# A change to a kernel

A Trainium2 kernel in raw Bass. Each change is traced through the code before it is run; then its result is given, and at the end why.

## The kernel

This version passes the check below. Parts that the changes do not touch are left out, as marked.

~~~python
from contextlib import ExitStack
import itertools
import numpy as np
import concourse.bass as bass
from concourse import mybir
ALU = mybir.AluOpType
ACT = mybir.ActivationFunctionType
AX_X = mybir.AxisListType.X
F32 = mybir.dt.float32
F32R = mybir.dt.float32r
BF16 = mybir.dt.bfloat16
U32 = mybir.dt.uint32
P = 128
D = 128
NB, S = 8, 512
NT = S // P
H, HD = 16, 8
E0, K0, I0 = 32, 8, 64
NP = E0 // 2
NPS = NP + 1
E1, I1 = 8, 512
HC = I1 // P
NJ = E1 * HC
# ... lines 24 to 26 left out
NPART = 3
GQ = D // HD
QK_ROWS = 6 * HD
GATE0, UP0, DOWN0, WR0 = 0, NPS, 2 * NPS, 3 * NPS
# ... lines 31 to 34 left out
BG, BU, BDS, BR0, B1, B2, BR1 = 0, NPS, 2 * NPS, 2 * NPS + 1, 2 * NPS + 2, 2 * NPS + 2 + NJ, 2 * NPS + 2 + NJ + E1
NBIAS = BR1 + 1
C_ID, C_NEG, C_NEGT, C_SEL0, C_SEL1 = 0, P, 2 * P, 3 * P, 3 * P + NP * P
NCONST = C_SEL1 + E1 * P
C_OSEL = NCONST
NCONST_ALL = C_OSEL + 4 * (HD + 1)
# ... lines 41 to 46 stand in the diff
LOAD1 = NW1 * P // (NW1_LOADS * NB)
VC = HD + 1
QUAD = 4
NQ = H // QUAD
NBLK = S // 32
ONE = 1
ROUND = 16
DOWNS = ("down0", "down1", "down2")
TAIL = {
# ... lines 56 to 66 left out
    ("ffn1", "attn1"): ((0, "pe", "pv_last"), (0, "dve", "half"), (0, "dve", "fin"), (3, "act", "aT_hi"),
                        (3, "dve", "aT_lo"), (5, "pe", "proj"), (7, "dve", "y_norm"), (8, "pool", "y_rstd"), (10, "dve", "y_scale"), (11, "pool", "y_add")),
}
# ... lines 70 to 82 stand in the diff
    "attn0": (None, 4, 4, 5, 6, 6, 7, 8, 8),
    "ffn1": (14, 17, 17, 18, 19, 19, 20, 21, 21),
# ... lines 85 to 91 stand in the diff
NS1 = NQ * NT
# ... lines 93 to 111 left out
class Steps:
    def __init__(self, sem, per):
        self.sem, self.per = sem, per
    def begin(self, visit):
        self.base, self.k = visit * self.per, 0
    def mark(self, ins):
        ins.then_inc(self.sem, 1)
        self.k += 1
        return self.base + self.k
    def end(self):
        assert self.k == self.per, (self.k, self.per)
# ... lines 123 to 126 left out
        def sb(name, shape, dt, stack=part):
            return alloc(name, shape, dt, stack)
# ... lines 129 to 136 left out
        self.attn = sb(which + "_attn", [P, NBLK, PC], F32)
# ... lines 138 to 148 left out
def build(nc, x_in, w0, w1, wa, biases, bd3, rows, consts, out, scratch, mixed):
    nc.disable_value_cache = True
    ctx = ExitStack()
    with ctx:
        def sb(name, shape, dt, stack=ctx):
            return stack.enter_context(nc.sbuf_tensor(name, shape, dt))
        def sem(name):
            return ctx.enter_context(nc.semaphore(name))
        x = sb("x", [P, NB * NT, D], F32)
        wa_hi, wa_lo = sb("wa_hi", [P, 2, 4, P], F32R), sb("wa_lo", [P, 2, 4, P], F32R)
        bias = sb("bias", [P, NBIAS], F32)
# ... lines 160 to 167 stand in the diff
        stats, mv = sb("stats", [P, NT, 6], F32), sb("mv", [P, NT, 2], F32)
        ve, rstd = sb("ve", [P, NT], F32), sb("rstd", [P, NT], F32)
        y_stats, y_mv = sb("y_stats", [P, NT, 6], F32), sb("y_mv", [P, NT, 2], F32)
# ... lines 171 to 177 stand in the diff
        m8 = sb("m8", [P, NT, 8], F32)
        i8 = sb("i8", [P, NT, 8], U32)
# ... lines 180 to 186 stand in the diff
        w0_hi, w0_lo = sb("w0_hi", [P, NW0, P], F32R), sb("w0_lo", [P, NW0, P], F32R)
        aT_mix = mixed_sb
        with ExitStack() as part:
            mem0 = AttnMemory("attn0", sb, part)
# ... lines 191 to 205 stand in the diff
        with ExitStack() as part:
            probs = sb("probs", [P, PRING, QUAD, S], F32, part)
# ... lines 208 to 214 stand in the diff
        w_in = [sem(f"w_in{i}") for i in range(4)]
        w_hi_done, w_lo_done = sem("w_hi_done"), sem("w_lo_done")
        w1_in, w1_hi_done, w1_lo_done = sem("w1_in"), sem("w1_hi_done"), sem("w1_lo_done")
        const_ready, pool_init = sem("const_ready"), sem("pool_init")
        ln_steps = Steps(sem("ln_steps"), 13)
# ... lines 220 to 237 stand in the diff
        init0, init1 = Steps(sem("init0_steps"), 3), Steps(sem("init1_steps"), 3)
        s_ready, k_zeroed, mx_zeroed = sem("s_ready"), sem("k_zeroed"), sem("mx_zeroed")
        s_used, neg_max = sem("s_used"), Steps(sem("neg_max_steps"), 2)
        q_ps, q_full = sem("q_ps"), sem("q_full")
        st_ready, p0_full, p0_masked, pv0_done = map(sem, ("st_ready", "p0_full", "p0_masked", "pv0_done"))
        s1_ps, p1_ready, pv1_done = sem("s1_ps"), [sem(f"p1_ready{j}") for j in range(QUAD)], sem("pv1_done")
        o_turned, eps_added, rden_ready, attn_ready = map(sem, ("o_turned", "eps_added", "rden_ready", "attn_ready"))
# ... lines 245 to 249 left out
        loads = []
        for src, hi, lo, n in ((w0, w0_hi, w0_lo, NW0 * P), (wa, wa_hi, wa_lo, 8 * P)):
            hif = hi.rearrange("p a b -> p (a b)") if len(hi.shape) == 3 else hi.rearrange("p a b c -> p (a b c)")
            lof = lo.rearrange("p a b -> p (a b)") if len(lo.shape) == 3 else lo.rearrange("p a b c -> p (a b c)")
# ... lines 254 to 261 stand in the diff
            def __init__(self, s, c):
                self.s, self.c, self.kind = s, c, STAGES[s]
                fixed = isinstance(c, int)
                self.first, self.last = fixed and c == 0, fixed and c == NB - 1
                self.very_first = self.first and s == 0
                self.causal = self.kind == "attn0"
                self.layer = 0 if self.causal else 1
                self.mem = {"attn0": mem0, "attn1": mem1}.get(self.kind)
                self.next_kind = STAGES[s + 1] if s + 1 < len(STAGES) else ""
                self.g_positive = not (self.first and STAGES[:s].count(self.kind) == 0)
            def stages_before(self, kind):
                return sum(a[:len(kind)] == kind for a in STAGES[:self.s])
            @property
            def G(self):
                return self.s * NB + self.c
            @property
            def g(self):
                return self.stages_before(self.kind) * NB + self.c
            @property
            def gf(self):
                return self.stages_before("ffn") * NB + (self.c if self.kind[:3] == "ffn" else 0)
            @property
            def ga(self):
                return self.stages_before("attn") * NB + self.c
            @property
            def parity(self):
                return self.c % 2
            @property
            def half(self):
                return 0 if self.kind[:4] == "attn" else self.parity
            def before(self):
                if self.first:
                    return Chunk(self.s - 1, NB - 1) if self.s else None
                return Chunk(self.s, self.c - 1)
            def after(self):
                if self.last:
                    return Chunk(self.s + 1, 0) if self.s + 1 < len(STAGES) else None
                return Chunk(self.s, self.c + 1)
        def settle(eng):
            if eng.engine not in passed:
                passed[eng.engine] = sem(f"passed{len(passed)}")
            eng.sem_inc(passed[eng.engine], 1)
        def products(eng, o, w_hi_, w_lo_, v_hi, v_lo, start=True, stop=True, **kw):
            eng.matmul(o, w_hi_, v_hi, start=start, stop=False, **kw)
            eng.matmul(o, w_hi_, v_lo, start=False, stop=False, **kw)
            return eng.matmul(o, w_lo_, v_hi, start=False, stop=stop, **kw)
        def reader(i, ring, n):
            if i >= ring:
                return i - ring + 1
            return max(r for r in range(n) if r % ring == i) + 1 - n
        def slot_steps(table, who, slot):
            return [step for at, engine, step in table if engine == who and at == slot]
        def prep_table(body_kind, kind, behind=""):
# ... lines 315 to 321 left out
        def run(eng, who, prep, tail_, main, between=None):
# ... lines 323 to 347 left out
        def xs_of(ch):
# ... lines 349 to 358 stand in the diff
            return 32 * (ch.ga + 1) + 48 * (ch.g + 1 if ch.causal else NB)
# ... lines 360 to 378 left out
        def pe_prep(eng, step, ch):
            w_hi_, w_lo_, blk, ne = (w0_hi, w0_lo, WR0, E0) if ch.kind == "ffn0" else (w1_hi, w1_lo, WR1, E1)
            if step == "turn":
                eng.wait_ge(ln_steps.sem, ch.G * 13 + 13)
                after_attn = ch.first and ch.s and STAGES[ch.s - 1][:4] == "attn"
                if ch.kind[:4] == "attn" and not ch.first or after_attn:
                    eng.wait_ge(v_ready, ch.stages_before("attn") * NB if after_attn else ch.ga)
                    if ch.kind == "attn0" and ch.before().first:
                        eng.wait_ge(x_done, ONE + ch.G - 1)
# ... lines 388 to 394 stand in the diff
            if step == "logits":
                eng.wait_ge(xnT_lo_ready, ch.G + 1)
                if ch.s == FIRST1 and ch.first:
                    eng.wait_ge(w1_lo_done, ONE + 1)
                products(eng, bank7[:, :], w_hi_[:, blk, :], w_lo_[:, blk, :],
                         xnT_hi[:, ch.half, :], xnT_lo[:, ch.half, :]).then_inc(lgT_ps, 1)
            if step == "lg":
                eng.wait_ge(lgT_ready, ch.gf + 1)
                settle(eng)
                for t in range(NT):
                    ins = eng.transpose(bank7[:, t * ne:(t + 1) * ne], lgT[0:ne, t * P:(t + 1) * P], ident[0:ne, 0:ne])
                ins.then_inc(lg_ps, 1)
            if step == "wT":
# ... lines 408 to 414 stand in the diff
            if step in ("k", "v"):
                eng.wait_ge(lo_cut, 2 * ch.ga + "qkv".index(step))
# ... lines 417 to 420 left out
            if step == "v":
                for t in range(NT):
                    ts = slice(t * P, (t + 1) * P)
                    ins = products(eng, bank7[:, ts], xnT_hi[:, ch.half, ts], xnT_lo[:, ch.half, ts],
                                   wa_hi[:, ch.layer, 2, :], wa_lo[:, ch.layer, 2, :])
                ins.then_inc(proj_ps, 1)
        def down0(eng, ch, p):
            eng.wait_ge(hi_ready, ch.g * NPS + p + 1)
# ... lines 429 to 440 stand in the diff
                eng.wait_ge(lo1p_ready, ROUND + ch.g * (NJ // 2) + j // 2 + 1)
# ... lines 442 to 447 left out
            ybank = bank[5 if e % 2 == 0 else 3]
# ... lines 449 to 478 left out
        def pe_tail(eng, step, ch):
# ... lines 480 to 485 left out
            if step == "y_tok":
                if ch.kind == "ffn0":
                    eng.wait_ge(yT_ready, ch.g + 1)
                else:
                    eng.wait_ge(acc_ready, ROUND + ch.g * E1 + E1)
# ... lines 491 to 502 stand in the diff
            if step == "pv_2":
                pv0(eng, ch, NQ - 1, 2)
            if step == "proj":
# ... lines 506 to 513 left out
                for t in range(NT):
                    ts = slice(t * P, (t + 1) * P)
                    ins = products(eng, tail_bank(ch)[:, ts], mem.aT_hi[:, ts], mem.aT_lo[:, ts],
                                   wa_hi[:, ch.layer, WO, :], wa_lo[:, ch.layer, WO, :])
# ... lines 518 to 544 stand in the diff
                        ins = eng.matmul(bank6[:, e:e + 1], w[:, DOWN1 + k, :].bitcast(F32), bias[:, B1 + k:B1 + k + 1],
                                         start=(i == 0), stop=(i == HC - 1))
                ins.then_inc(b2_ps, 1)
                eng.wait_ge(silu_ready, ROUND + ch.gf * NPS)
                eng.wait_ge(prod_ready, ROUND + ch.gf * NPS)
                eng.wait_ge(hid_ready, ROUND + ch.gf * NPS)
            behind = reader(j, 3, NJ) - 1
# ... lines 552 to 564 stand in the diff
            which = Q_FILLS[fill][0]
            return range(QUAD) if which is None else (2 * which, 2 * which + 1)
# ... lines 567 to 649 left out
        def act_prep(eng, step, ch):
            ne, br = (E0, BR0) if ch.kind == "ffn0" else (E1, BR1)
            if step == "hi":
                eng.wait_ge(xnT_ps, ONE + ch.G + 1)
                eng.activation(xnT_hi[:, ch.half, :], bank7[:, :], ACT.Copy).then_inc(xnT_hi_ready, 1)
            if step == "lgT":
                eng.wait_ge(lgT_ps, ch.gf + 1)
                eng.activation(lgT[0:ne, :], bank7[0:ne, :], ACT.Identity, bias=bias[0:ne, br:br + 1]).then_inc(lgT_ready, 1)
            if step == "aff":
                eng.wait_ge(lg_ps, ch.gf + 1)
                src = bank7[:, 0:NT * ne].rearrange("p (t e) -> p t e", e=ne)
                eng.activation(aff[:, :, 0:ne], src, ACT.Sigmoid if ch.kind == "ffn0" else ACT.Copy).then_inc(aff_ready, 1)
            if step == "exp" and ch.kind == "ffn1":
                eng.wait_ge(mx_ready, ch.g + 1)
# ... lines 664 to 670 stand in the diff
                eng.activation(ch.mem.parts[:, i, 0, :], bank7[:, :], ACT.Copy, scale=SCALE if i == 0 else 1.0).then_inc(hi_cut, 1)
            if step == "v_out":
                eng.wait_ge(proj_ps, 3 * ch.ga + 3)
                eng.wait_ge(v_put, NQ * ch.ga)
                eng.activation(ch.mem.v_tok[:, :, :, :, :].rearrange("p t q h d -> p (t q h d)"), bank7[:, :], ACT.Copy).then_inc(v_ready, 1)
# ... lines 676 to 682 stand in the diff
                    eng.wait_ge(mix_in, 16 * (ch.g + 1))
                    eng.wait_ge(attn_ready, 2 * ch.ga + (2 if ch.last else 3))
                else:
                    eng.wait_ge(aT_ready, ch.ga + 1)
                eng.activation(mem.aT_hi[:, :], (mixed_sb if ch.causal else mem.aT)[:, :], ACT.Copy).then_inc(aT_hi_ready, 1)
        def act_ffn0(eng, ch, p):
# ... lines 689 to 698 stand in the diff
                i = W1_AT.index(p)
                eng.wait_ge(w1_in, 16 * (NW1_LOADS * ch.c + i + 1))
                eng.activation(w1_hif[:, bass.ds((NW1_LOADS * ch.c + i) * LOAD1, LOAD1)], stage_w1[:, :], ACT.Copy).then_inc(w1_hi_done, 1)
            if p == NPS - 1:
                hi_part(p)
        def act_ffn1(eng, ch, j):
# ... lines 705 to 715 stand in the diff
                eng.wait_ge(lo1p_ready, ROUND + ch.g * half + reader(i, NHID, half))
                eng.activation(hid[:, i % NHID, :], bank[j % 3][:, :], ACT.Relu, bias=bias[:, B1 + j:B1 + j + 1]).then_inc(hid1_ready, 1)
# ... lines 718 to 790 left out
        def route0(eng, ch, part):
# ... lines 792 to 809 left out
            if part == "d":
                v = st.mark(eng.tensor_tensor(sel[:, :, :], sel[:, :, :], aff[:, :, :], ALU.not_equal))
                eng.wait_ge(st.sem, v)
# ... lines 813 to 830 stand in the diff
            st = top1
            r, w, bc = sel[:, :, 0:E1], wgt[:, :, 0:E1], over_experts
# ... lines 833 to 858 left out
            if part == "d":
                eng.wait_ge(e_ready, ch.g + 1)
                v = st.mark(eng.tensor_reduce(den[:, 0, :], w, AX_X, ALU.add))
                eng.wait_ge(st.sem, v)
# ... lines 863 to 883 stand in the diff
                eng.sem_inc(acc_ready, 1)
# ... lines 885 to 907 stand in the diff
        def dve_ffn1(eng, ch, j):
# ... lines 909 to 1007 left out
        def dve_tail(eng, step, ch):
            if step == "combine":
                combine(eng, ch, E1 - 1)
# ... lines 1011 to 1017 stand in the diff
# ... lines 1018 to 1100 left out
        def mask(eng, ch, n):
# ... lines 1102 to 1108 left out
            eng.affine_select(tile, tile, pattern=[[0, 2 if fill < 2 else 4], [1, P]], compare_op=ALU.is_ge, fill=0.0,
                              base=0, channel_multiplier=-1).then_inc(p0_masked, 1)
        def pool_main(eng, ch, slot):
            if ch.kind == "ffn0":
# ... lines 1113 to 1115 left out
                if ch.s == FIRST1 - 1 and p in W1_AT:
                    i = W1_AT.index(p)
                    cols = bass.ds((NW1_LOADS * ch.c + i) * LOAD1, LOAD1)
# ... lines 1119 to 1125 stand in the diff
                if j % 2 == 0:
# ... lines 1127 to 1157 left out
        def heads_out(eng, ch):
            eng.wait_ge(aT_ready, ch.ga + 1)
            settle(eng)
            heads = mixed[bass.ds(ch.ga, 1), :, :].rearrange("g (a j d) s -> g j a d s", j=QUAD, d=HD)[0]
            for j in range(QUAD):
                eng.dma_start(heads[j], ch.mem.aT[PC * j:PC * (j + 1), :]).then_inc(perm_out, 16)
        def heads_back(eng, ch):
            eng.wait_ge(perm_out, 64 * (ch.ga + 1))
            settle(eng)
            eng.wait_ge(aT_lo_ready, ch.ga)
# ... lines 1168 to 1184 stand in the diff
                    read_stacks(eng, after, 0)
                if before.kind == "attn0":
# ... lines 1187 to 1191 left out
                if not ch.last:
                    for g in range(2, NQ):
                        read_stacks(eng, after, g)
            elif after is not None and after.kind[:4] == "attn":
# ... lines 1196 to 1209 stand in the diff
            for n, (src, _, _, cols) in enumerate(loads):
                if n >= 4:
                    eng.wait_ge(w_lo_done, n - 3)
                if n < len(loads) - 1:
                    eng.dma_start(stage_w[:, n % 4, 0:cols], src).then_inc(w_in[n % 4], 16)
                else:
                    eng.dma_start(stage_w[:, n % 4, 0:cols - P], src[:, 0:cols - P]).then_inc(w_in[n % 4], 16)
# ... lines 1217 to 1222 stand in the diff
                    dma_body(eng, s, c)
                dma_body(eng, s, NB - 1)
# ... lines 1225 to 1230 left out
        def _(eng):
            for counts in (lo_ready, lo1p_ready):
                eng.sem_inc(counts, ROUND)
# ... lines 1234 to 1252 stand in the diff
                elif ch.kind == "ffn1":
# ... lines 1254 to 1260 left out
        def _(eng):
            for counts in (x_done, w1_lo_done):
                eng.sem_inc(counts, ONE)
# ... lines 1264 to 1279 stand in the diff
            for n, (_, hi, lo, cols) in enumerate(loads):
                eng.wait_ge(w_hi_done, n + 1)
# ... lines 1282 to 1287 stand in the diff
                    st = init1
                    st.begin(0)
# ... lines 1290 to 1315 left out
        def _(eng):
            for counts in (xnT_ps,):
                eng.sem_inc(counts, ONE)
# ... lines 1319 to 1325 stand in the diff
                elif ch.kind == "ffn1":
# ... lines 1327 to 1340 left out
    w1 = np.concatenate([
        pad(f["L1_ffn_Wr"], P), cols(f["L1_ffn_W1"]), f["L1_ffn_W2"].reshape(NJ, P, D).transpose(1, 0, 2).reshape(P, -1)], 1)
# ... lines 1343 to 1348 left out
    bd3 = np.tile(f["L0_ffn_bd"], (NPART, 1))
    rows = np.tile(np.stack([f["L0_attn_bo"], f["L1_attn_b_out"], f["L1_attn_gamma"], f["L1_attn_beta"]])[None], (P, 1, 1))
    r = np.arange(P)
    consts = np.zeros((P, NCONST_ALL), np.float32)
# ... lines 1353 to 1358 left out
    for part in range(NPART):
# ... lines 1360 to 1376 left out
    scratch = nc.dram_tensor("parts_dram", (2 * NB, 2, H, QK_ROWS, S), BF16, kind="Internal").ap()
# ... lines 1378 to 1382 left out
~~~

## The check

Each version is built for the chip and then run in the instruction-level simulator with its race detector on. The run must end, and the outputs must be finite and agree with the reference within bounds. A version can fail by a data race, a semaphore race, a deadlock, NaN or inf, wrong values, a read of memory that it has not written, or a refusal by the build. The simulator fills memory that was never written with NaN and refuses most reads of bytes that still belong to an earlier tile. The race detector takes semaphore waits and drains, with what follows from them, as order. Queue order serves between TensorE's matmuls and transposes, except in the row-tile case below; on another engine it does not order a compute instruction's write after an earlier compute instruction's read, whatever the distance. It also counts as data races, when nothing orders them, two engines on one PSUM bank and 32-partition quadrant, reads included; two matmuls from different row tiles of one tiling mode into one bank and quadrant; and two Pool instructions in which different Q7 cores both read or both write the same 16 partitions, the cores being counted from each operand's start partition. A wait on an engine's compute instruction covers its earlier compute instructions. Most reads of SBUF or PSUM bytes last written under another tensor's name are refused, padding included.

## Change 1, to the kernel above

~~~diff
--- before.py
+++ after.py
@@ -41,6 +41,8 @@
 STAGES = ("ffn0", "attn0", "ffn0", "ffn1", "attn1", "ffn1")
 FIRST1 = 3
 LAG = 3
+NWB = 4
+NGATE = 3
 NH0, NH1 = 5, 4
 NHID = 3
 NW1_LOADS = 4
@@ -70,13 +72,13 @@
 QKV_STEPS = (("pool", "keep"), ("pe", "q"), ("act", "q_hi"), ("dve", "q_lo"), ("pe", "k"), ("act", "k_hi"), ("dve", "k_lo"), ("pe", "v"), ("act", "v_out"))
 NORM_STEPS = (("dve", "ln_a"), ("dve", "ln_b"), ("pool", "rstd"), ("dve", "xn_a"), ("dve", "xn_b"), ("pe", "turn"), ("act", "hi"), ("dve", "lo"))
 ROUTE_STEPS = (("pe", "logits"), ("act", "lgT"), ("pe", "lg"), ("act", "aff"), ("dve", "top_a"), ("dve", "top_b"), ("dve", "top_c"),
-               ("act", "exp"), ("dve", "top_d"), ("dve", "top_e"), ("pe", "wT"), ("act", "wT_out"))
+               ("act", "exp"), ("dve", "top_d"), ("pe", "wT"), ("act", "wT_out"))
 PREP = {
-    "ffn0": ((0, 1, 2, 3, 4, 6, 6, 7), (8, 8, 9, 9, 10, 11, 12, 12, 13, 14, 16, 16)),
-    "ffn0 after attn0": ((6, 6, 7, 9, 9, 10, 10, 10), (11, 11, 12, 12, 13, 13, 13, 14, 15, 15, 16, 16)),
-    "attn0": ((0, 0, 0, 1, 1, 2, 2, 3), (5, 5, 6, 6, 7, 7, 7, 8, 9, 9, 11, 11)),
-    "ffn1": ((4, 5, 6, 8, 9, 12, 12, 14), (16, 16, 18, 18, 19, 20, 21, 23, 24, 25, 28, 28)),
-    "attn1": ((0, 0, 1, 2, 2, 3, 3, 3), (8, 8, 9, 9, 10, 10, 10, 11, 12, 12, 13, 13)),
+    "ffn0": ((0, 0, 1, 2, 3, 4, 4, 5), (6, 6, 7, 7, 8, 9, 10, 10, 11, 12, 12)),
+    "ffn0 after attn0": ((4, 4, 5, 8, 8, 10, 10, 11), (12, 12, 13, 13, 13, 13, 14, 14, 14, 15, 15)),
+    "attn0": ((0, 0, 0, 1, 1, 2, 2, 3), (5, 5, 6, 6, 7, 7, 7, 8, 9, 11, 11)),
+    "ffn1": ((4, 5, 6, 8, 9, 12, 12, 14), (16, 16, 18, 18, 19, 20, 21, 23, 24, 26, 26)),
+    "attn1": ((0, 0, 1, 2, 2, 3, 3, 3), (8, 8, 9, 9, 10, 10, 10, 11, 12, 13, 13)),
 }
 QKV_AT = {
     "ffn0": (None, 11, 11, 11, 12, 12, 12, 13, 14),
@@ -85,7 +87,9 @@
     "attn1": (11, 4, 4, 4, 5, 5, 5, 7, 7),
 }
 FIRST_PUT = {"ffn0": 16, "ffn1": 25}
-W1_AT = (10, 12, 14, 16)
+W1_AT = (5, 8, 11, 14)
+W1_BEFORE = (4, 9, 12, 15)
+HEADS_AT = (5, 7)
 PC = 32
 NROW = 3
 PRING = 3
@@ -160,8 +164,7 @@
         row = sb("row", [P, 4, D], F32)
         ident_r = sb("ident", [P, P], F32R)
         ident = ident_r[:, :].bitcast(F32)
-        cbf = sb("cbf", [P, NCONST], BF16)
-        bd_parts = sb("bd_parts", [96, NPART, D], BF16)
+        cbf = sb("cbf", [P, C_SEL0], BF16)
         xn = sb("xn", [P, NT, D], F32)
         mixed_sb = sb("mixed_sb", [P, S], F32)
         xnT_hi, xnT_lo = sb("xnT_hi", [P, 2, S], F32R), sb("xnT_lo", [P, 2, S], F32R)
@@ -171,7 +174,7 @@
         rden = sb("rden", [P, 2, NBLK, 2], F32)
         y_ve, y_rstd = sb("y_ve", [P, NT], F32), sb("y_rstd", [P, NT], F32)
         mhalf = sb("mhalf", [P, NT], F32)
-        wT = sb("wT", [96, 2, S], BF16)
+        wT = sb("wT", [E0, S], F32)
         yT = sb("yT", [P, S], F32)
         lgT = sb("lgT", [E0, S], F32)
         aff, sel, wgt = (sb(n, [P, NT, E0], F32) for n in ("aff", "sel", "wgt"))
@@ -180,7 +183,6 @@
         i8f = sel[:, :, E1:2 * E1]
         iota8 = sb("iota8", [P, NT, 8], F32)
         den = sb("den", [P, 2, NT], F32)
-        wparts = sb("wparts", [P, NT, NPART * E0], BF16)
         nb1, b2f = sb("nb1", [P, NJ], F32), sb("b2f", [P, E1], F32)
         with ExitStack() as part:
             mem1 = AttnMemory("attn1", sb, part)
@@ -191,15 +193,17 @@
         w1_hi, w1_lo = sb("w1_hi", [P, NW1, P], F32R), sb("w1_lo", [P, NW1, P], F32R)
         with ExitStack() as part:
             stage_w = sb("stage_w", [P, 4, LOAD], F32, part)
-            stage_c = sb("stage_c", [P, NCONST_ALL], F32, part)
-            stage_bd = sb("stage_bd", [96, 2, D], F32, part)
+            stage_c = sb("stage_c", [P, C_SEL0], F32, part)
+            stage_bd = sb("stage_bd", [96, D], F32, part)
         with ExitStack() as part:
-            gate = sb("gate", [P, 2, S], F32, part)
             prod = sb("prod", [P, 2, S], F32, part)
             hid = sb("hid", [P, NHID, S], F32, part)
             h_hi, h_lo = sb("h_hi", [P, NH0, S], F32R, part), sb("h_lo", [P, NH0, S], F32R, part)
+            gate = sb("gate", [P, S], F32, part)
+            wb = sb("wb", [P, NWB, S], F32, part)
+            hs = sb("hs", [P, S], F32, part)
             stage_w1 = sb("stage_w1", [P, LOAD1], F32, part)
-        rb, zed = gate, prod
+        zed = prod
         with ExitStack() as part:
             probs0 = sb("probs0", [P, NF, 2, S], F32, part)
             mx = sb("mx", [P, NT, P], F32R, part)
@@ -208,7 +212,6 @@
         pair = [ctx.enter_context(nc.psum_tensor(f"pair{i}", [P, 2, S], F32)) for i in range(NPAIR)]
         bank6, bank7 = (ctx.enter_context(nc.psum_tensor(f"bank{i}", [P, S], F32)) for i in (6, 7))
         bank = [pair[i // 2][:, i % 2, :] for i in range(2 * NPAIR)] + [bank6, bank7]
-        bank7h = bank7[:, :].bitcast(BF16)
         identb = cbf[:, C_ID:C_ID + P]
         neg = cbf[:, C_NEG:C_NEG + P]
         x_in_sem, small_in = sem("x_in_sem"), sem("small_in")
@@ -220,18 +223,20 @@
         rstd_ready, xnT_ps, xnT_hi_ready, xnT_lo_ready = map(sem, ("rstd_ready", "xnT_ps", "xnT_hi_ready", "xnT_lo_ready"))
         lgT_ps, lgT_ready, lg_ps, aff_ready, wT_ps, wT_ready = map(sem, (
             "lgT_ps", "lgT_ready", "lg_ps", "aff_ready", "wT_ps", "wT_ready"))
-        top0 = Steps(sem("top0_steps"), 18)
-        top1 = Steps(sem("top1_steps"), 22)
+        top0 = Steps(sem("top0_steps"), 14)
+        top1 = Steps(sem("top1_steps"), 18)
         mx_ready, e_ready = sem("mask_ready"), sem("exp_ready")
-        g_ready, u_ready, wb_ready = sem("g_ready"), sem("u_ready"), sem("wb_ready")
+        g_ready, u_ready = sem("g_ready"), sem("u_ready")
+        w_out, wb_in, hs_in, hs_zeroed = sem("w_out"), [sem(f"wb_in{i}") for i in range(NWB)], sem("hs_in"), sem("hs_zeroed")
+        bd_hi_done, bd_lo_done = sem("bd_hi_done"), sem("bd_lo_done")
         silu_ready, prod_ready, hid_ready = sem("silu_ready"), sem("prod_ready"), sem("hid_ready")
         hi_ready, lo_ready, h_used = sem("hi_ready"), sem("lo_ready"), sem("h_used")
-        y_ps, yT_ready, y_tok = sem("y_ps"), sem("yT_ready"), sem("y_tok")
+        yT_ready, y_tok = sem("yT_ready"), sem("y_tok")
         x_done = sem("x_done")
         u1_ready, hid1_ready, hi1a_ready, hi1v_ready, lo1p_ready, lo1v_ready, h1_used = map(sem, (
             "u1_ready", "hid1_ready", "hi1a_ready", "hi1v_ready", "lo1p_ready", "lo1v_ready", "h1_used"))
         b2_ps, b2_folded = sem("b2_ps"), sem("b2_folded")
-        rb_ps, rb_ready, ze_ready, acc_ready = map(sem, ("rb_ps", "rb_ready", "ze_ready", "acc_ready"))
+        ze_ready, acc_ready = map(sem, ("ze_ready", "acc_ready"))
         proj_ps, hi_cut, lo_cut, v_ready = map(sem, ("proj_ps", "hi_cut", "lo_cut", "v_ready"))
         v_put, zeroed = sem("v_put"), sem("zeroed")
         scr_w, st_in = sem("scratch_written"), [sem(f"stack_in{g}") for g in range(NQ)]
@@ -254,8 +259,10 @@
             for a in range(0, n, LOAD):
                 b = min(n, a + LOAD)
                 loads.append((src[:, a:b], hif[:, a:b], lof[:, a:b], b - a))
-        stacks = scratch.rearrange("g i h r s -> (g i h r s)").bitcast(F32).rearrange(
-            "(n i h r s) -> n i h r s", i=2, h=H, r=PC, s=S)[0]
+        areas = scratch.rearrange("g i h r s -> (g i h r s)").bitcast(F32).rearrange(
+            "(n i h r s) -> n i h r s", i=2, h=H, r=PC, s=S)
+        stacks, weights = areas[0], areas[1].rearrange("i h r s -> (i h) r s")
+        bd_rows = slice(I0, I0 + E0)
         w1_hif, w1_lof = (w.rearrange("p a b -> p (a b)") for w in (w1_hi, w1_lo))
         passed = {}
         class Chunk:
@@ -349,10 +356,12 @@
             return x[:, bass.ds(ch.c * NT, NT), :]
         def tail_bank(ch):
             return bank[4] if ch.kind == "attn1" and not ch.last else bank7
-        def y_bank(ch):
-            return bank7 if ch.kind == "ffn0" else bank6
-        def weight_bank(p):
-            return bank[4] if p % 2 == 0 else bank6
+        def gate_bank(p):
+            return bank[(0, 1, 4)[p % NGATE]]
+        def weights_in(ch, i):
+            uses = NP // NWB * 2 * ch.stages_before("ffn0") * NB + E1 // NWB * ch.stages_before("ffn1") * NB
+            mine, each = (NP // NWB, 2) if ch.kind == "ffn0" else (E1 // NWB, 1)
+            return wb_in[i % NWB], 16 * (uses + each * (mine * ch.c + i // NWB + 1))
         def row_of(i):
             return row[:, i, :].unsqueeze(1).broadcast_to([P, NT, D])
         def stacks_in(ch):
@@ -388,7 +397,9 @@
                     elif ch.kind == "attn0" or after_attn and STAGES[ch.s - 1] == "attn0":
                         eng.wait_ge(x_done, ONE + ch.G - 2)
                 elif not ch.very_first:
-                    eng.wait_ge(x_done, ONE + ch.G - 1)
+                    eng.wait_ge(wT_ready, ch.gf if ch.kind[:3] == "ffn" else ch.stages_before("ffn") * NB)
+                    if not ch.first and ch.before().first and ch.s and STAGES[ch.s - 1][:4] == "attn":
+                        eng.wait_ge(x_done, ONE + ch.G - 1)
                 for t in range(NT):
                     ins = eng.transpose(bank7[:, t * P:(t + 1) * P], xn[:, t, :], ident[:, :])
                 ins.then_inc(xnT_ps, 1)
@@ -408,7 +419,7 @@
                 st = top0 if ch.kind == "ffn0" else top1
                 eng.wait_ge(st.sem, ch.g * st.per + st.per)
                 for t in range(NT):
-                    ins = eng.transpose(bank7h[0:NPART * ne, t * P:(t + 1) * P], wparts[:, t, 0:NPART * ne], identb)
+                    ins = eng.transpose(bank7[0:ne, t * P:(t + 1) * P], wgt[:, t, 0:ne], ident[:, :])
                 ins.then_inc(wT_ps, 1)
             if step == "q":
                 eng.wait_ge(xnT_lo_ready, ch.G + 1)
@@ -429,12 +440,9 @@
             eng.wait_ge(lo_ready, ROUND + ch.g * NPS + p + 1)
             if p == 0 and ch.g_positive:
                 eng.wait_ge(yT_ready, ch.g)
-            products(eng, bank[5][:, :], w0_hi[:, DOWN0 + p, :], w0_lo[:, DOWN0 + p, :],
-                     h_hi[:, p % NH0, :], h_lo[:, p % NH0, :], start=(p == 0), stop=False).then_inc(h_used, 1)
-            if p == NPS - 1:
-                for j in range(NPART):
-                    ins = eng.matmul(bank[5][:, :], bd_parts[:, j, :], wT[:, ch.parity, :], start=False, stop=(j == NPART - 1))
-                ins.then_inc(y_ps, 1)
+            ins = products(eng, bank[5][:, :], w0_hi[:, DOWN0 + p, :], w0_lo[:, DOWN0 + p, :],
+                           h_hi[:, p % NH0, :], h_lo[:, p % NH0, :], start=(p == 0), stop=(p == NPS - 1))
+            ins.then_inc(h_used, 1)
         def down1(eng, ch, j):
             e = j // HC
             if j % 2 == 0:
@@ -491,12 +499,8 @@
                 eng.wait_ge(x_done, ONE + ch.G)
                 if ch.s == FIRST1 - 1 and ch.last or ch.s == FIRST1 and ch.first:
                     eng.wait_ge(b2_folded, 1)
-                if ch.kind == "ffn0" and ch.last and ch.next_kind == "attn0":
-                    eng.wait_ge(v_ready, ch.stages_before("attn") * NB + 1)
-                elif ch.kind == "ffn0":
-                    eng.wait_ge(wT_ready, ch.gf + 2)
                 for t in range(NT):
-                    ins = eng.transpose(y_bank(ch)[:, t * P:(t + 1) * P], yT[:, t * P:(t + 1) * P], ident[:, :])
+                    ins = eng.transpose(bank6[:, t * P:(t + 1) * P], yT[:, t * P:(t + 1) * P], ident[:, :])
                 ins.then_inc(y_tok, 1)
             if step == "pv_last":
                 pv1(eng, ch, NS1 - 1)
@@ -518,27 +522,17 @@
                 ins.then_inc(o_ps, 1)
         def pe_ffn0(eng, ch, p):
             base = ROUND + ch.g * NPS
-            eng.wait_ge(silu_ready, base + reader(p, 2, NPS))
+            eng.wait_ge(hid_ready, base + reader(p, NGATE, NPS))
             xh, xl = xnT_hi[:, ch.half, :], xnT_lo[:, ch.half, :]
-            products(eng, bank[p % 2][:, :], w0_hi[:, GATE0 + p, :], w0_lo[:, GATE0 + p, :], xh, xl).then_inc(g_ready, 1)
-            if p:
-                weight(eng, ch, p - 1)
-            eng.wait_ge(prod_ready, ROUND + ch.g * NPS + reader(p, 2, NPS))
-            products(eng, bank[2 + p % 2][:, :], w0_hi[:, UP0 + p, :], w0_lo[:, UP0 + p, :],
-                     xnT_hi[:, ch.half, :], xnT_lo[:, ch.half, :]).then_inc(u_ready, 1)
+            products(eng, gate_bank(p)[:, :], w0_hi[:, GATE0 + p, :], w0_lo[:, GATE0 + p, :], xh, xl).then_inc(g_ready, 1)
+            eng.wait_ge(prod_ready, base + reader(p, 2, NPS))
+            products(eng, bank[2 + p % 2][:, :], w0_hi[:, UP0 + p, :], w0_lo[:, UP0 + p, :], xh, xl).then_inc(u_ready, 1)
             if p >= LAG:
                 down0(eng, ch, p - LAG)
-        def weight(eng, ch, p):
-            if p == 0:
-                eng.wait_ge(wT_ready, ch.gf + 1)
-            if p == 1 and ch.first and ch.s:
-                eng.wait_ge(o_turned, 2 * ch.stages_before("attn") * NB)
-            eng.wait_ge(hid_ready, ROUND + ch.g * NPS + (p - 1 if p > 1 else p - 2))
-            eng.matmul(weight_bank(p)[:, :], cbf[0:NPART * E0, C_SEL0 + p * P:C_SEL0 + (p + 1) * P], wT[:, ch.parity, :],
-                       start=True, stop=True).then_inc(wb_ready, 1)
         def pe_ffn1(eng, ch, j):
             if j == 0 and ch.s == FIRST1 and ch.first:
                 eng.wait_ge(w1_lo_done, ONE + NW1_LOADS * NB)
+                eng.wait_ge(x_done, ONE + ch.G - 1)
                 for e in range(E1):
                     shifted = range(e * HC + 1, (e + 1) * HC, 2)
                     for i, (k, w) in enumerate(itertools.product(shifted, (w1_hi, w1_lo))):
@@ -552,13 +546,6 @@
             eng.wait_ge(lo1v_ready if behind % 2 else hid1_ready, ROUND + ch.g * (NJ // 2) + behind // 2 + 1)
             products(eng, bank[j % 3][:, :], w1_hi[:, UP1 + j, :], w1_lo[:, UP1 + j, :],
                      xnT_hi[:, ch.half, :], xnT_lo[:, ch.half, :]).then_inc(u1_ready, 1)
-            if j % HC == 1:
-                e = j // HC
-                if e == 0:
-                    eng.wait_ge(wT_ready, ch.gf + 1)
-                eng.wait_ge(rb_ready, ROUND + ch.g * E1 + e)
-                eng.matmul(bank[4][:, :], cbf[0:NPART * E1, C_SEL1 + e * P:C_SEL1 + (e + 1) * P],
-                           wT[0:NPART * E1, ch.parity, :], start=True, stop=True).then_inc(rb_ps, 1)
             if j >= LAG:
                 down1(eng, ch, j - LAG)
         def heads_in(fill):
@@ -664,7 +651,8 @@
                 eng.activation(wgt[:, :, 0:E1], sel[:, :, 0:E1], ACT.Exp).then_inc(e_ready, 1)
             if step == "wT_out":
                 eng.wait_ge(wT_ps, ch.gf + 1)
-                eng.activation(wT[0:NPART * ne, ch.parity, :], bank7h[0:NPART * ne, 0:S], ACT.Copy).then_inc(wT_ready, 1)
+                eng.wait_ge(w_out, 16 * ch.gf)
+                eng.activation(wT[0:ne, :], bank7[0:ne, :], ACT.Copy).then_inc(wT_ready, 1)
             if step in ("q_hi", "k_hi"):
                 i = "qk".index(step[0])
                 eng.wait_ge(proj_ps, 3 * ch.ga + i + 1)
@@ -676,7 +664,7 @@
         def act_tail(eng, step, ch):
             mem = ch.mem
             if step == "y_out":
-                eng.wait_ge(y_ps, ch.g + 1)
+                eng.wait_ge(h_used, ROUND + (ch.g + 1) * NPS)
                 eng.activation(yT[:, :], bank[5][:, :], ACT.Identity, bias=bias[:, BDS:BDS + 1]).then_inc(yT_ready, 1)
             if step == "aT_hi":
                 if ch.causal:
@@ -689,10 +677,15 @@
             def hi_part(q):
                 eng.wait_ge(hid_ready, ROUND + ch.g * NPS + q + 1)
                 eng.wait_ge(h_used, ROUND + ch.g * NPS + reader(q, NH0, NPS))
-                eng.activation(h_hi[:, q % NH0, :], hid[:, q % NHID, :], ACT.Copy).then_inc(hi_ready, 1)
+                if q == NP:
+                    eng.wait_ge(hs_in, 16 * (ch.g + 1))
+                    eng.wait_ge(hs_zeroed, 1)
+                eng.activation(h_hi[:, q % NH0, :], hid[:, q % NHID, :] if q < NP else hs[:, :], ACT.Copy).then_inc(hi_ready, 1)
             eng.wait_ge(g_ready, ch.g * NPS + p + 1)
-            eng.wait_ge(prod_ready, ROUND + ch.g * NPS + reader(p, 2, NPS))
-            eng.activation(gate[:, p % 2, :], bank[p % 2][:, :], ACT.Silu, bias=bias[:, BG + p:BG + p + 1]).then_inc(silu_ready, 1)
+            if p == NP:
+                eng.wait_ge(hid_ready, ROUND + ch.g * NPS)
+            eng.activation(gate_bank(p)[:, :] if p < NP else gate[:, :], gate_bank(p)[:, :], ACT.Silu,
+                           bias=bias[:, BG + p:BG + p + 1]).then_inc(silu_ready, 1)
             if p >= 1:
                 hi_part(p - 1)
             if ch.s == FIRST1 - 1 and p in W1_AT:
@@ -705,11 +698,6 @@
             if j == 0 and ch.s == FIRST1 and ch.first:
                 eng.wait_ge(lo_ready, ROUND + ch.gf * NPS)
                 eng.wait_ge(h_used, ROUND + ch.gf * NPS - LAG)
-            if j % HC == 2:
-                e = j // HC
-                eng.wait_ge(rb_ps, ch.g * E1 + e + 1)
-                eng.wait_ge(ze_ready, ROUND + ch.g * E1 + reader(e, 2, E1))
-                eng.activation(rb[:, e % 2, :], bank[4][:, :], ACT.Copy).then_inc(rb_ready, 1)
             if j % 2 == 0:
                 i, half = j // 2, NJ // 2
                 eng.wait_ge(u1_ready, ch.g * NJ + j + 1)
@@ -813,18 +801,7 @@
                 v = st.mark(eng.tensor_tensor(aff[:, :, :], aff[:, :, :], den[:, 1, :].unsqueeze(2).broadcast_to([P, NT, E0]), ALU.mult))
                 eng.wait_ge(st.sem, v)
                 st.mark(eng.tensor_tensor(wgt[:, :, :], aff[:, :, :], sel[:, :, :], ALU.mult))
-            if part == "e":
-                eng.wait_ge(st.sem, st.base + st.k)
-                weight_parts(eng, st, E0)
                 st.end()
-        def weight_parts(eng, st, ne):
-            v = st.mark(eng.tensor_copy(wparts[:, :, 0:ne], wgt[:, :, 0:ne]))
-            eng.wait_ge(st.sem, v)
-            v = st.mark(eng.tensor_tensor(sel[:, :, 0:ne], wgt[:, :, 0:ne], wparts[:, :, 0:ne], ALU.subtract))
-            eng.wait_ge(st.sem, v)
-            v = st.mark(eng.tensor_copy(wparts[:, :, ne:2 * ne], sel[:, :, 0:ne]))
-            eng.wait_ge(st.sem, v)
-            st.mark(eng.tensor_tensor(wparts[:, :, 2 * ne:3 * ne], sel[:, :, 0:ne], wparts[:, :, ne:2 * ne], ALU.subtract))
         def over_experts(ap):
             return ap.broadcast_to([P, NT, E1])
         def route1(eng, ch, part):
@@ -863,21 +840,18 @@
                 v = st.mark(eng.reciprocal(den[:, 1, :], den[:, 0, :]))
                 eng.wait_ge(st.sem, v)
                 st.mark(eng.tensor_tensor(w, w, over_experts(den[:, 1, :].unsqueeze(2)), ALU.mult))
-            if part == "e":
-                eng.wait_ge(st.sem, st.base + st.k)
-                weight_parts(eng, st, E1)
                 st.end()
         def combine(eng, ch, e):
             n = ch.g * E1 + e
             eng.wait_ge(h1_used, ROUND + (ch.g * E1 + e + 1) * HC)
-            eng.wait_ge(rb_ready, ROUND + ch.g * E1 + e + 1)
+            eng.wait_ge(*weights_in(ch, e))
             eng.wait_ge(acc_ready, ROUND + ch.g * E1 + e)
             ybank = bank[5 if e % 2 == 0 else 3]
             dst = yT[:, :] if e == 0 else zed[:, e % 2, :]
             if e == 0:
                 eng.wait_ge(y_tok, ch.gf)
             settle(eng)
-            eng.scalar_tensor_tensor(dst, ybank[:, :], b2f[:, e:e + 1], rb[:, e % 2, :],
+            eng.scalar_tensor_tensor(dst, ybank[:, :], b2f[:, e:e + 1], wb[:, e % NWB, :],
                                      ALU.add, ALU.mult).then_inc(ze_ready, 1)
             eng.wait_ge(ze_ready, ROUND + ch.g * E1 + e + 1)
             if e == 0:
@@ -885,23 +859,26 @@
             else:
                 eng.tensor_tensor(yT[:, :], yT[:, :], dst, ALU.add).then_inc(acc_ready, 1)
         def dve_ffn0(eng, ch, p):
-            eng.wait_ge(silu_ready, ROUND + ch.g * NPS + p + 1)
+            base = ROUND + ch.g * NPS
             eng.wait_ge(u_ready, ch.g * NPS + p + 1)
-            eng.wait_ge(hid_ready, ROUND + ch.g * NPS + reader(p, 2, NPS))
             if p == NP:
-                eng.wait_ge(lo_ready, ROUND + ch.g * NPS + reader(p, NHID, NPS))
+                eng.wait_ge(silu_ready, base + p + 1)
+                eng.wait_ge(lo_ready, base)
+                settle(eng)
+                eng.scalar_tensor_tensor(hs[0:I0, :], bank[2 + p % 2][0:I0, :], bias[0:I0, BU + p:BU + p + 1], gate[0:I0, :],
+                                         ALU.add, ALU.mult).then_inc(hid_ready, 1)
+                eng.wait_ge(hid_ready, base + p + 1)
+                eng.sem_inc(prod_ready, 1)
+                return
+            eng.wait_ge(hid_ready, base + reader(p, 2, NPS))
+            eng.wait_ge(*weights_in(ch, p))
             settle(eng)
-            dst = prod[:, p % 2, :] if p < NP else hid[:, p % NHID, :]
-            eng.scalar_tensor_tensor(dst, bank[2 + p % 2][:, :], bias[:, BU + p:BU + p + 1],
-                                     gate[:, p % 2, :], ALU.add, ALU.mult).then_inc(prod_ready if p < NP else hid_ready, 1)
-            if p == NP:
-                eng.wait_ge(hid_ready, ROUND + ch.g * NPS + p + 1)
-                eng.sem_inc(prod_ready, 1)
-            else:
-                eng.wait_ge(prod_ready, ROUND + ch.g * NPS + p + 1)
-                eng.wait_ge(lo_ready, ROUND + ch.g * NPS + reader(p, NHID, NPS))
-                eng.wait_ge(wb_ready, ch.g * NP + p + 1)
-                eng.tensor_tensor(hid[:, p % NHID, :], weight_bank(p)[:, :], prod[:, p % 2, :], ALU.mult).then_inc(hid_ready, 1)
+            eng.scalar_tensor_tensor(prod[:, p % 2, :], bank[2 + p % 2][:, :], bias[:, BU + p:BU + p + 1], wb[:, p % NWB, :],
+                                     ALU.add, ALU.mult).then_inc(prod_ready, 1)
+            eng.wait_ge(prod_ready, base + p + 1)
+            eng.wait_ge(silu_ready, base + p + 1)
+            eng.wait_ge(lo_ready, base + (reader(p, NHID, NP) if p >= NHID else reader(p, NHID, NP) - 1))
+            eng.tensor_tensor(hid[:, p % NHID, :], gate_bank(p)[:, :], prod[:, p % 2, :], ALU.mult).then_inc(hid_ready, 1)
         def fold_bias(eng):
             eng.wait_ge(b2_ps, 1)
             eng.tensor_tensor(b2f[:, :], bank6[:, 0:E1], bias[:, B2:B2 + E1], ALU.add).then_inc(b2_folded, 1)
@@ -1011,7 +988,7 @@
             if step == "x_up":
                 eng.wait_ge(y_tok, ch.gf + 1)
                 settle(eng)
-                eng.scalar_tensor_tensor(xs_of(ch), y_bank(ch)[:, :].rearrange("p (t d) -> p t d", d=D), 0.5, xs_of(ch),
+                eng.scalar_tensor_tensor(xs_of(ch), bank6[:, :].rearrange("p (t d) -> p t d", d=D), 0.5, xs_of(ch),
                                          ALU.mult, ALU.add).then_inc(x_done, 1)
             if step == "half":
                 take_half(eng, ch, 1)
@@ -1119,7 +1096,7 @@
                     eng.wait_ge(w1_hi_done, NW1_LOADS * ch.c + i + 1)
                     eng.tensor_tensor(w1_lof[:, cols], stage_w1[:, :], w1_hif[:, cols].bitcast(F32), ALU.subtract).then_inc(w1_lo_done, 1)
                 eng.wait_ge(hi_ready, ch.g * NPS + p + 1)
-                eng.tensor_tensor(h_lo[:, p % NH0, :], hid[:, p % NHID, :], h_hi[:, p % NH0, :].bitcast(F32),
+                eng.tensor_tensor(h_lo[:, p % NH0, :], hid[:, p % NHID, :] if p < NP else hs[:, :], h_hi[:, p % NH0, :].bitcast(F32),
                                   ALU.subtract).then_inc(lo_ready, 1)
             elif ch.kind == "ffn1":
                 j = slot
@@ -1168,17 +1145,57 @@
             settle(eng)
             eng.dma_start(mixed_sb[:, :].rearrange("p (h r) -> p h r", h=H),
                           mixed[bass.ds(ch.ga, 1), :, :].rearrange("g (h d) (q r) -> g (d q) h r", d=HD, q=GQ)[0]).then_inc(mix_in, 16)
+        def store_weights(eng, ch):
+            ne = E0 if ch.kind == "ffn0" else E1
+            eng.wait_ge(wT_ready, ch.gf + 1)
+            settle(eng)
+            eng.dma_start(weights[bass.ds(ch.gf, 1), 0:ne, :].rearrange("g e s -> (g e) s"), wT[0:ne, :]).then_inc(w_out, 16)
+        def spread(eng, ch, i):
+            if i == 0:
+                eng.wait_ge(w_out, 16 * (ch.gf + 1))
+            before = ch.before()
+            if i >= NWB:
+                if ch.kind == "ffn0":
+                    eng.wait_ge(prod_ready, ROUND + ch.g * NPS + i - NWB + 1)
+                else:
+                    eng.wait_ge(ze_ready, ROUND + ch.g * E1 + i - NWB + 1)
+            elif before is not None and before.kind == "ffn0":
+                eng.wait_ge(prod_ready, ROUND + before.g * NPS + NP - NWB + i + 1)
+            elif before is not None and before.kind == "ffn1":
+                eng.wait_ge(ze_ready, ROUND + before.g * E1 + E1 - NWB + i + 1)
+            settle(eng)
+            experts = (2 * i, 2 * i + 1) if ch.kind == "ffn0" else (i,)
+            n = P // len(experts)
+            for k, e in enumerate(experts):
+                src = weights[bass.ds(ch.gf, 1), e:e + 1, :].rearrange("g e s -> (g e) s").broadcast_to([n, S])
+                eng.dma_start(wb[n * k:n * (k + 1), i % NWB, :], src).then_inc(weights_in(ch, i)[0], 16)
+        def shared_weights(eng, ch):
+            eng.wait_ge(lo_ready, ROUND + ch.g * NPS)
+            eng.wait_ge(hs_zeroed, 1)
+            settle(eng)
+            src = weights[bass.ds(ch.gf, 1), 0:E0, :].rearrange("g e s -> (g e) s")
+            eng.dma_start(hs[bd_rows, :], src).then_inc(hs_in, 16)
+        def w1_piece(eng, ch, i):
+            eng.wait_ge(w1_lo_done, ONE + NW1_LOADS * ch.c + i)
+            eng.dma_start(stage_w1[:, :], w1[:, bass.ds((NW1_LOADS * ch.c + i) * LOAD1, LOAD1)]).then_inc(w1_in, 16)
         def dma_body(eng, s, c):
             ch = Chunk(s, c)
             before, after = ch.before(), ch.after()
-            if s == FIRST1 - 1:
-                if ch.first:
-                    heads_out(eng, before)
-                    heads_back(eng, before)
-                    eng.wait_ge(x_done, ONE + s * NB)
-                for i in range(NW1_LOADS):
-                    eng.wait_ge(w1_lo_done, ONE + NW1_LOADS * ch.c + i)
-                    eng.dma_start(stage_w1[:, :], w1[:, bass.ds((NW1_LOADS * ch.c + i) * LOAD1, LOAD1)]).then_inc(w1_in, 16)
+            if ch.kind == "ffn0":
+                for p in range(NWB, NP):
+                    if s == FIRST1 - 1 and p in W1_BEFORE:
+                        w1_piece(eng, ch, W1_BEFORE.index(p))
+                    spread(eng, ch, p)
+                    if p == NWB:
+                        shared_weights(eng, ch)
+                    if ch.first and before is not None and before.kind == "attn0":
+                        if p == HEADS_AT[0]:
+                            heads_out(eng, before)
+                        if p == HEADS_AT[1]:
+                            heads_back(eng, before)
+            if ch.kind == "ffn1":
+                for e in range(NWB, E1):
+                    spread(eng, ch, e)
             if ch.kind == "attn0":
                 if not ch.last:
                     write_stacks(eng, after)
@@ -1196,14 +1213,18 @@
                 write_stacks(eng, after)
                 for g in range(NQ):
                     read_stacks(eng, after, g)
+            if after is not None and after.kind[:3] == "ffn":
+                store_weights(eng, after)
+                for i in range(NWB):
+                    spread(eng, after, i)
         block = ctx.enter_context(nc.Block())
         @block.sync
         def _(eng):
             eng.dma_start(x[:, :, :], x_in).then_inc(x_in_sem, 16)
-            eng.dma_start(stage_c[:, :], consts).then_inc(small_in, 16)
+            eng.dma_start(stage_c[:, :], consts[:, 0:C_SEL0]).then_inc(small_in, 16)
             eng.dma_start(bias[:, :], biases).then_inc(small_in, 16)
             eng.dma_start(row[:, :, :], rows).then_inc(small_in, 16)
-            eng.dma_start(stage_bd[:, 0, :], bd3).then_inc(small_in, 16)
+            eng.dma_start(stage_bd[:, :], bd3).then_inc(small_in, 16)
             eng.wait_ge(zeroed, 2)
             for i, src in enumerate((mixed_sb, mem0.aT)):
                 eng.dma_start(stacks[i, :, NROW * HD:PC, :], src[:, :]).then_inc(scr_w, 16)
@@ -1217,6 +1238,9 @@
                     by_strip = src[:, cols - P:cols].rearrange("(g j d) n -> j g d n", j=QUAD, d=HD)
                     for j in range(QUAD):
                         eng.dma_start(stage_w[PC * j:PC * (j + 1), n % 4, cols - P:cols], by_strip[j]).then_inc(w_in[n % 4], 16)
+            store_weights(eng, Chunk(0, 0))
+            for i in range(NWB):
+                spread(eng, Chunk(0, 0), i)
             for s in range(len(STAGES)):
                 dma_body(eng, s, 0)
                 with eng.Fori(1, NB - 1) as c:
@@ -1234,19 +1258,21 @@
             eng.memset(mhalf[:, :], -0.5).then_inc(pool_init, 1)
             eng.memset(mixed_sb[:, :], 0.0).then_inc(zeroed, 1)
             eng.memset(mem0.aT[:, :], 1.0).then_inc(zeroed, 1)
+            eng.memset(hs[I0:P, :], 0.0).then_inc(hs_zeroed, 1)
             eng.wait_ge(pool_init, 1)
             run(eng, "pool", pool_prep, pool_tail, pool_main)
         @block.scalar
         def _(eng):
-            for counts in (silu_ready, rb_ready, hid1_ready, p1_ready[0], p1_ready[1]):
+            for counts in (silu_ready, hid1_ready, p1_ready[0], p1_ready[1]):
                 eng.sem_inc(counts, ROUND)
             eng.wait_ge(small_in, 64)
             eng.activation(ident_r[:, :], stage_c[:, C_ID:C_ID + P], ACT.Copy).then_inc(const_ready, 1)
-            eng.activation(cbf[:, :], stage_c[:, 0:NCONST], ACT.Copy).then_inc(const_ready, 1)
+            eng.activation(cbf[:, :], stage_c[:, :], ACT.Copy).then_inc(const_ready, 1)
             for n, (_, hi, _, cols) in enumerate(loads):
                 eng.wait_ge(w_in[n % 4], 16 * (n // 4 + 1) + (16 * QUAD if n == len(loads) - 1 else 0))
                 eng.activation(hi, stage_w[:, n % 4, 0:cols], ACT.Copy).then_inc(w_hi_done, 1)
             eng.wait_ge(w_lo_done, len(loads))
+            eng.activation(w0_hi[bd_rows, DOWN0 + NP, :], stage_bd[bd_rows, :], ACT.Copy).then_inc(bd_hi_done, 1)
             def main(eng, ch, slot):
                 if ch.kind == "ffn0":
                     act_ffn0(eng, ch, slot)
@@ -1264,16 +1290,6 @@
             for counts in (prod_ready, hid_ready, ze_ready, acc_ready, lo1v_ready, p1_ready[2], p1_ready[3]):
                 eng.sem_inc(counts, ROUND)
             eng.wait_ge(small_in, 64)
-            bd_steps = Steps(sem("bd_steps"), 2 * NPART - 1)
-            bd_steps.begin(0)
-            for j in range(NPART):
-                src = stage_bd[:, 0, :] if j == 0 else stage_bd[:, 1, :]
-                v = bd_steps.mark(eng.tensor_copy(bd_parts[:, j, :], src))
-                eng.wait_ge(bd_steps.sem, v)
-                if j < NPART - 1:
-                    v = bd_steps.mark(eng.tensor_tensor(stage_bd[:, 1, :], src, bd_parts[:, j, :], ALU.subtract))
-                    eng.wait_ge(bd_steps.sem, v)
-            bd_steps.end()
             for e in range(E1):
                 eng.memset(iota8[:, :, e], float(e)).then_inc(const_ready, 1)
             eng.tensor_scalar(nb1[:, :], bias[:, B1:B1 + NJ], -1.0, None, ALU.mult).then_inc(const_ready, 1)
@@ -1282,6 +1298,9 @@
                 eng.tensor_tensor(lo, stage_w[:, n % 4, 0:cols], hi.bitcast(F32), ALU.subtract).then_inc(w_lo_done, 1)
             eng.wait_ge(x_in_sem, 16)
             eng.wait_ge(w_lo_done, len(loads))
+            eng.wait_ge(bd_hi_done, 1)
+            eng.tensor_tensor(w0_lo[bd_rows, DOWN0 + NP, :], stage_bd[bd_rows, :], w0_hi[bd_rows, DOWN0 + NP, :].bitcast(F32),
+                              ALU.subtract).then_inc(bd_lo_done, 1)
             def ones(s):
                 if s + 1 < len(STAGES) and STAGES[s + 1] == "attn1":
                     eng.wait_ge(x_done, ONE + s * NB)
@@ -1319,7 +1338,7 @@
             for counts in (h_used, h1_used, pv1_done):
                 eng.sem_inc(counts, ROUND)
             eng.wait_ge(const_ready, 2 + E1 + 1)
-            eng.wait_ge(w_lo_done, len(loads))
+            eng.wait_ge(bd_lo_done, 1)
             def main(eng, ch, slot):
                 if ch.kind == "ffn0":
                     pe_ffn0(eng, ch, slot)
~~~

### Trace

1. Inventory, in diff order.
 - NWB=4 and NGATE=3 are added.
 - `top_e` goes, and the PREP tables have 11 route entries.
 - W1_AT becomes (5,8,11,14); W1_BEFORE and HEADS_AT are new.
 - `cbf` shrinks; `bd_parts` and `wparts` go; `wT` becomes fp32 [32,512].
 - `stage_c` and `stage_bd` shrink; the ffn part gains `wb` and `hs`, and `gate` halves.
 - `top0` is 14, `top1` is 18; semaphores `w_out`, `wb_in[4]`, `hs_in`, `hs_zeroed`, `bd_*` are new.
 - DRAM `weights` is `areas[1]`.
 - Gate banks are 0, 1, 4; token output always uses bank6; `turn` waits differ.
 - Weight matmuls and `rb` are replaced by DMA broadcasts.
 - The down bias becomes rows 64:96 of block DOWN0+16.
 - SyncE gets `store_weights`, `spread`, `shared_weights`, `w1_piece`; the `x_done` wait before the w1 loads goes.

2. Table lengths. ROUTE_STEPS has 11 entries. The ffn0 row (6,6,7,7,8,9,10,10,11,12,12) has 11, and the other four rows also count 11. `weight_parts` made four marks: 18-4=14 and 22-4=18, with `st.end()` now in part d. The `Steps` assertion holds.

3. Gate banks. p=0 waits `hid_ready` at base+reader(0,3,17): last r is 15, so base-1, which covers p=15 in bank0. p=1 gives base (p=16, bank1). p=2 gives base-2 (p=14, bank4). p=3 gives base+1. p=16 gives base+14, after p=13 in bank1. ACT writes Silu in place as fp32, legal in PSUM; DVE reads it after `silu_ready` base+p+1. Each DVE instruction has one PSUM tensor input. The bank cannot be rewritten before its hid read.

4. prod and hid rings. `prod` p=0 waits `hid_ready` base, p=5 waits base+4, both covering the last read of that slot. For hid, p=0 waits `lo_ready` base-1 (p=15 of the previous chunk), p=1 base-3 (p=13), p=2 base-2 (p=14), p=9 base+7 (p=6). Right despite the 17-count chunk, because slot 16 now lives in `hs`.

5. `hs`. DVE writes rows 0:64 after `lo_ready` base; DMA writes rows 64:96 after `lo_ready` base and `hs_zeroed`; ACT waits `hid_ready` base+17, `hs_in` and `hs_zeroed`. `gate` is rewritten only after `hid_ready` base. Would attention or the load staging overwrite the one-time zeros in rows 96:128? Byte offset of `hs` in its part: 4+6+10+10+2+8 = 40 KiB. The overlapping parts are `probs0` (NF times 4 KiB) plus 2 KiB of `mx`, `probs` (24 KiB), and `stage_w` (16·LOAD bytes) plus 2 KiB. NF and LOAD are left out. NF up to 9 leaves it intact. NF up to 7 also keeps `wb` (32 to 40 KiB) clear of attn0's last reads. No printed line shows an overlap.

6. Bias rows. `bd3` repeats the 32 rows three times, so stage rows 64:96 hold the whole down bias. ACT writes the hi rows after `w_lo_done`, DVE the lo rows after `bd_hi_done`, PE waits `bd_lo_done`. Transposed fp32 weights in `hs` rows 64:96 meet those rows in the contraction, so values agree.

7. `wb` counts. An ffn0 chunk fills each slot four times with two DMAs: 16·8 per chunk. For c=0, i=0 the wait is 32; i=4 gives 64; i=12 gives 128; c=1, i=0 gives 160. ffn1 fills twice with one DMA, 16·(uses+2c+i//4+1). Both halves raise the same semaphore but the wait needs both totals, so the Trainium skill's DMA page warning about early engine completions in a shared count does not bite. Refill i waits `prod_ready` base+i-3; across chunks i=0 waits the previous base+13, the p=12 use. Ordered.

8. DRAM. The fp32 scratch has 12 areas; `areas[1]` flattened gives 32 rows groups of [32,512], and gf reaches 31. `store_weights` is followed by `w_out` 16·(gf+1) before any spread reads. ACT waits 16·gf before rewriting `wT`. No read precedes its write.

9. `wgt` is now read by PE. The next chunk's DVE writes follow `aff_ready`, which follows `lg_ps`, a later PE instruction than the `wT` transposes. That chain closes the write after read.

10. bank7 and bank6. `turn` waits `wT_ready` gf, the last ACT read of bank7; after attention chunk 1 also waits `x_done`, covering `tail_bank`. `y_tok` in bank6 waits `x_done` ONE+G. The b2 matmuls wait ONE+G-1 (chunk 22), and chunk 23's `y_tok` waits `b2_folded`. The first attn0 use of bank6 after ffn0's last `x_up` is in left-out lines; nothing printed makes it early. `y_out` waits `h_used` base+17, the final down product, in place of `y_ps`.

11. Deadlock of SyncE. w1 piece 1 is issued at p=9 after `spread(8)` needed prod of p=4, and ACT takes it at slot 8. Piece 2 follows prod p=7 for slot 11; piece 3 follows prod p=10 for slot 14. Heads: `heads_out` follows `spread(5)` (prod p=1), `heads_back` follows `spread(7)` (prod p=3). ACT and DVE must not block in `aT_hi`/`aT_lo` before DVE's slot 3 product. That TAIL row is left out, so no cycle is shown. `wT_out` for the next chunk is slot 12 (slot 15 in the first ffn0 chunk after attn0), and of SyncE's DMAs it waits only for the previous store.

12. The dropped wait `x_done, ONE + s * NB`. `mem0` is freed before `w1_hi` and `w1_lo` are placed, so they share bytes. In stage 2 chunk 0, ACT and Pool write w1 columns at slot 5 and slot 8, while attn0's last heads may still leave `mem0.aT`, and `proj` may still read `aT_hi`, up to slot 10. NW1 is about 65, so each piece is some 1 KiB, at the bottom of `w1_hi` and of `w1_lo`. Which `mem0` field lies there is in left-out lines. If it is the q/k parts or stacks, their reads are already waited for; if it is `aT`, `aT_hi` or `aT_lo`, a data race. This stays the open risk.

13. Space. `cbf` gives back 6144 bytes, `bd_parts` and `wparts` 768 each; the ffn part grows 8192. Growth is at most 512 bytes, less if the staging part dominated; the total cannot be formed.

14. Weighing. Every count formed from printed lines agrees: rings, `wb_in`, steps, banks. The riskiest new access is the early w1 write over `mem0` in step 12, with the alias of `hs` and `wb` next; neither is shown to collide. For `wb` itself, `eng.wait_ge(*weights_in(ch, p))` and the `prod_ready` wait in `spread` close it. The forecast is a pass, with a data race as the main alternative.

Verdict before the run: it passes the check (chance of passing: 62 in 100).

### Result

The version was refused by the build.

~~~text
AssertionError: ran out of SBUF while allocating tensor stage_w1 (dt.float32[128, 260]); need 1040B, have 576B (base=228768, top=229344)
  line 1398, in kernel: build(nc, *args, out, scratch, mixed)
  line 205, in build: stage_w1 = sb("stage_w1", [P, LOAD1], F32, part)
  line 158, in sb: return stack.enter_context(nc.sbuf_tensor(name, shape, dt))
~~~

## Trying a fix

The message says that `stage_w1`, 260 fp32 or 1040 bytes per partition, finds only 576 bytes between 228768 and 229344. The shortage is 464 bytes. The ffn part holds `prod` 4096, `hid` 6144, `h_hi` and `h_lo` 20480, `gate` 2048, `wb` 8192 and `hs` 2048 bytes before it, so it starts at 185760. The change freed 7680 bytes in front of the part, but `wb` and `hs` add 10240 and halving `gate` returns only 2048. `wb` set the shortage off. A repair must free 464 bytes. `gate` now serves only p=16, and `prod[:, 0, :]` is idle after the `hid` product of p=14 until the next chunk. Using it frees 2048 bytes and keeps every DMA buffer; the Silu write must wait for `hid_ready` base+15.

~~~diff
--- before.py
+++ after.py
@@ -200,5 +200,4 @@
             hid = sb("hid", [P, NHID, S], F32, part)
             h_hi, h_lo = sb("h_hi", [P, NH0, S], F32R, part), sb("h_lo", [P, NH0, S], F32R, part)
-            gate = sb("gate", [P, S], F32, part)
             wb = sb("wb", [P, NWB, S], F32, part)
             hs = sb("hs", [P, S], F32, part)
@@ -684,6 +683,6 @@
             eng.wait_ge(g_ready, ch.g * NPS + p + 1)
             if p == NP:
-                eng.wait_ge(hid_ready, ROUND + ch.g * NPS)
-            eng.activation(gate_bank(p)[:, :] if p < NP else gate[:, :], gate_bank(p)[:, :], ACT.Silu,
+                eng.wait_ge(hid_ready, ROUND + ch.g * NPS + reader(p, 2, NPS))
+            eng.activation(gate_bank(p)[:, :] if p < NP else prod[:, p % 2, :], gate_bank(p)[:, :], ACT.Silu,
                            bias=bias[:, BG + p:BG + p + 1]).then_inc(silu_ready, 1)
             if p >= 1:
@@ -866,5 +865,5 @@
                 eng.wait_ge(lo_ready, base)
                 settle(eng)
-                eng.scalar_tensor_tensor(hs[0:I0, :], bank[2 + p % 2][0:I0, :], bias[0:I0, BU + p:BU + p + 1], gate[0:I0, :],
+                eng.scalar_tensor_tensor(hs[0:I0, :], bank[2 + p % 2][0:I0, :], bias[0:I0, BU + p:BU + p + 1], prod[0:I0, p % 2, :],
                                          ALU.add, ALU.mult).then_inc(hid_ready, 1)
                 eng.wait_ge(hid_ready, base + p + 1)
~~~

`stage_w1` now ends at 227760, below 229344. ACT's `hi_part(14)` already waited for base+15, so the new wait adds no cycle; DVE reads after `silu_ready` base+17, and the next chunk's `prod` write waits for `hid_ready` base. `wb` moves down to 30 KiB, which could meet attention buffers whose count is left out. The early w1 write over `mem0`, with its `x_done` wait removed, is the larger risk that the build error may have hidden. Chance of passing: 57 in 100.

The patched version failed with a data race.

~~~text
RaceCondition: Serialization hazard (Pool instruction with Q7 core 4 writing SBUF partitions 64-79 then Pool instruction with Q7 core 0 writing SBUF partitions 64-79): the earlier instruction is Pool instruction #7 and engine Pool is only synchronized with Pool instructions through #4 when the current instruction issues; two Q7 cores both reading, or both writing, the same 16 SBUF partitions at the same time can corrupt data and hang the Pool engine (seen on trn2 hardware). Make the Pool engine wait for the earlier instruction's completion before it issues the current one.
Earlier instruction:
I-2089 :  PL Memset out=[dt.float32@attn0_aT_set:[[512, 128], [1, 512]]] mode=Const constant=1065353216  update:S[zeroed]++1
Current instruction:
I-2090 :  PL Memset out=[dt.float32@hs_set+32768:[[512, 64], [1, 512]]] mode=Const constant=0  update:S[hs_zeroed]++1
~~~

### A second try, on top of the first

The space fault is gone: the version builds, and a second fault that it hid now shows. `eng.memset(hs[I0:P, :], 0.0)`, which the change added, starts at partition 64, so its core 0 writes partitions 64-79. The memset of `mem0.aT` just before it starts at partition 0, and there core 4 writes 64-79. Nothing makes Pool wait between them: it is synchronized only through instruction #4, and the earlier memset is #7. The same slip threatens the next Pool instruction that starts at partition 0 and writes 64-79, since only `pool_init` is awaited. Two waits or explicit drains would do, or a memset whose cores match its neighbours. Starting at partition 0, `hs[:, :]`, cures both sides with one line; its extra zeros in rows 0:64 must land before DVE writes there.

~~~diff
--- before.py
+++ after.py
@@ -1258,5 +1258,5 @@
             eng.memset(mixed_sb[:, :], 0.0).then_inc(zeroed, 1)
             eng.memset(mem0.aT[:, :], 1.0).then_inc(zeroed, 1)
-            eng.memset(hs[I0:P, :], 0.0).then_inc(hs_zeroed, 1)
+            eng.memset(hs[:, :], 0.0).then_inc(hs_zeroed, 1)
             eng.wait_ge(pool_init, 1)
             run(eng, "pool", pool_prep, pool_tail, pool_main)
~~~

Every core now writes its own 16 partitions in both memsets. DVE first writes `hs[0:I0, :]` at p=16, after waiting for `lo_ready` counts of Pool instructions that follow the memset, and the bias DMA waits for `hs_zeroed`, so the wider write is ordered. `ROUND` alone would not order it. The remaining risk lies in what the early stop hid: w1 pieces written over `mem0` without the old `x_done` wait, and left-out attention buffers near `wb`. Chance of passing: 60 in 100.

The patched version passed the check.

The run confirms that both patches together pass; the patched version was not run on a chip. They cure the space fault and the Pool hazard. `gate` is gone and every other buffer of the change stays. It gives up a little independence: the last Silu of a chunk now needs `prod` slot 0 free. The move of `wb` and the early w1 write over `mem0` raised no complaint, though no run tested the space patch alone to its end.

## Why change 1 failed

Space in SBUF is fixed when the kernel is built: the persistent tensors and the largest overlaid part must fit together. Before the change the FFN part was 8192 bytes smaller and the tensors in front of it 7680 larger, so `stage_w1` ended 512 bytes lower and fitted with 48 bytes spare.

The second fault has its own rule. The Q7 cores are counted from the start partition of the operand, and consecutive Pool instructions are no barrier between cores. Two of them that both write, or both read, the same 16 partitions from different cores need a completion wait or an explicit drain in between. Before the change the neighbouring memsets all started at partition 0, so each core met only its own partitions. This hazard is real on trn2.

On a chip. The build refuses this version, so no program exists and nothing reaches a chip.

The trace in hindsight. Step 13 is the failure. It bounded the growth at 512 bytes, then closed on "the total cannot be formed". Nearly every persistent `sb` line is printed. `NW0` is 52 blocks if `WR0 = 3 * NPS` is the last, and `NW1` is 65 from the concatenation (router, 32, 32). Summing gives 169156 persistent bytes, 43008 for the FFN part before `stage_w1`, and 1040 for it: 213204 before padding. The Trainium skill's SBUF page leaves about 208 KiB, 212992 bytes. The sum is already over, while 512 less fits.

Step 5 treated the `hs` zeroing only as a question of waits on `hs_zeroed` by other engines and of aliases. It did not ask on which partition the memset starts, or what Pool runs next to it, and the run of the first try failed there.

The early w1 writes of step 12 are unchanged in the patched version, and its run reported no race there. The lines that would show which `mem0` field they meet are left out.

To carry over. When a change trades constants for new staging buffers in a nearly full SBUF, add up every persistent tensor and the largest overlaid part in bytes against the usable 208 KiB. A net growth of 512 bytes can decide the build. For a new Pool instruction, also compare its start partition with those of the Pool instructions not yet waited for, and add a wait where different cores would meet on the same 16 partitions.
